# A change to a kernel

A Trainium2 kernel in raw Bass. Each change is traced through the code before it is run; then its result is given, and at the end why.

## The inputs

From the reference program:

~~~python
kernel_name = 'mk_seq_preln_d1_jaxref_r8_cb44a8'
~~~

The reference program's inputs, by name, type and shape:

~~~text
L0_attn_x: float32 [4, 1024, 128]
L0_attn_Wq: float32 [128, 128]
L0_attn_bq: float32 [128]
L0_attn_Wk: float32 [128, 128]
L0_attn_bk: float32 [128]
L0_attn_Wv: float32 [128, 128]
L0_attn_bv: float32 [128]
L0_attn_Wo: float32 [128, 128]
L0_attn_bo: float32 [128]
L0_attn_m: float32 [16]
L0_ffn_router_w: float32 [16, 128]
L0_ffn_gate_up_proj: float32 [16, 128, 256]
L0_ffn_down_proj: float32 [16, 128, 128]
L0_ffn_shared_gate_w: float32 [512, 128]
L0_ffn_shared_up_w: float32 [512, 128]
L0_ffn_shared_down_w: float32 [128, 512]
~~~

## The kernel

This version passes the check below. Parts that the changes do not touch are left out, as marked.

~~~python
from contextlib import ExitStack
import numpy as np
import concourse.bass as bass
from concourse import mybir
ALU = mybir.AluOpType
ACT = mybir.ActivationFunctionType
AX = mybir.AxisListType
F32 = mybir.dt.float32
F32R = mybir.dt.float32r
I32 = mybir.dt.int32
P = 128
def build_block(nc, x, Wq, bq, Wk, bk, Wv, bv, Wo, bo, m, router_w, gate_up, down, shared_gate, shared_up,
                shared_down, out):
    B, S, D = x.shape
    HEADS = m.shape[0]
    HD = D // HEADS
    E, _, F2 = gate_up.shape
    F = F2 // 2
    SF = shared_gate.shape[0]
    T = B * S
    NT = T // P
    TB = S // P
    Q = 4
    NQ = NT // Q
    QB = TB // Q
    KC = SF // P
    NG = -(-(NT + E - 1) // Q)
    SLOTS = NG * Q
    QKV = 3 * D
    W = D + 1
    QRING = 2
    RING = 3
    EPS = 1e-5
    C1 = 2
# ... lines 35 to 41 left out
    assert D == P and F == P and QB == 2 and NG == 12 and KC == 4 and E * REG < FAR
# ... lines 43 to 46 left out
    with ExitStack() as ctx:
        def sb(name, shape, dt=F32):
            return ctx.enter_context(nc.sbuf_tensor(name, shape, dt))
        def sem(name):
            return ctx.enter_context(nc.semaphore(name))
# ... lines 52 to 57 stand in the diff
        nm2 = sb("nm2", [P, NT])
        st2 = sb("st2", [P, NT, 6])
        mv2 = sb("mv2", [P, NT, 2])
        rs2 = sb("rs2", [P, NT])
        w_o = sb("w_o", [P, D])
        ident = sb("ident", [P, P])
        before = sb("before", [P, P])
# ... lines 65 to 71 left out
        rwT = sb("rwT", [P, E])
# ... lines 73 to 106 left out
        with ExitStack() as attention:
            def sb_a(name, shape, dt=F32):
                return attention.enter_context(nc.sbuf_tensor(name, shape, dt))
# ... lines 110 to 116 stand in the diff
            vkm = sb_a("vkm", [P, 2, D])
            wb = sb_a("wb", [P, 2, D])
            w_qkv = sb_a("w_qkv", [P, QKV])
            b_qkv = sb_a("b_qkv", [P, QKV])
            center = sb_a("center", [P, P])
            w_c = sb_a("w_c", [P, QKV])
            m_col = sb_a("m_col", [P, 1])
            m_tmp = sb_a("m_tmp", [P, 4])
            head_mask = sb_a("head_mask", [P, D])
            rw_in = sb_a("rw_in", [E, D])
# ... lines 127 to 135 left out
        xg = sb("xg", [P, SLOTS, W])
# ... lines 137 to 139 left out
        esc = sb("esc", [P, SLOTS])
        xgT = sb("xgT", [P, 2, Q * P])
        eg_act = sb("eg_act", [P, 2, Q, F])
        e_act = sb("e_act", [P, 2, Q, F])
# ... lines 144 to 146 left out
        bank = [ctx.enter_context(nc.psum_tensor(f"bank{i}", [P, 512], F32)) for i in range(4)]
        pair = ctx.enter_context(nc.psum_tensor("quad_banks", [P, 4, 512], F32))
        ps_xT, ps_qy, ps_vk, ps_log = bank
# ... lines 150 to 152 left out
        ld_x = [sem(f"ld_x{c}") for c in range(NQ)]
        ld_wg, ld_wd, ld_m = sem("ld_wg"), sem("ld_wd"), sem("ld_m")
        ld_b, ld_bo, ld_wo, ld_wa, ld_ws = sem("ld_b"), sem("ld_bo"), sem("ld_wo"), sem("ld_wa"), sem("ld_ws")
        k_col, k_id, k_pool, k_ids = sem("k_col"), sem("k_id"), sem("k_pool"), sem("k_ids")
        z_done, zero_st = sem("z_done"), sem("zero_st")
        dch = sem("dch")
        ach = sem("ach")
        m_step = sem("m_step")
        var1, std1, rstd1 = sem("var1"), sem("std1"), sem("rstd1")
        center_rdy, wc_mm, wc_rdy, bo_rdy = sem("center_rdy"), sem("wc_mm"), sem("wc_rdy"), sem("bo_rdy")
        xT_mm, xT_sb = sem("xT_mm"), sem("xT_sb")
        qkv_mm, qkv_sb, sq_done = sem("qkv_mm"), sem("qkv_sb"), sem("sq_done")
        ssum, floored, nrm, rn_rdy = sem("ssum"), sem("floored"), sem("nrm"), sem("rn_rdy")
        v_rdy, q_rdy = sem("v_rdy"), sem("q_rdy")
        vk_mm, vkm_rdy, wb_mm, wb_rdy = sem("vk_mm"), sem("vkm_rdy"), sem("wb_mm"), sem("wb_rdy")
        qT_mm, qT_sb, y_mm, x1_rdy = sem("qT_mm"), sem("qT_sb"), sem("y_mm"), sem("x1_rdy")
        var2, std2, rstd2, h_rdy = sem("var2"), sem("std2"), sem("rstd2"), sem("h_rdy")
        su_mm, su_cp, su_lo, log_mm = sem("su_mm"), sem("su_cp"), sem("su_lo"), sem("log_mm")
        hT_hi_rdy, hT_rdy = sem("hT_hi_rdy"), sem("hT_rdy")
        cnt_rdy, seen_rdy, base_mm, pos_rdy = sem("cnt_rdy"), sem("seen_rdy"), sem("base_mm"), sem("pos_rdy")
        tot_mm, cols_rdy, cols_mm, table_rdy = sem("tot_mm"), sem("cols_rdy"), sem("cols_mm"), sem("table_rdy")
        scat = [sem("scat0"), sem("scat1")]
# ... lines 175 to 181 stand in the diff
        y_st = [sem(f"y_st{i}") for i in range(YRING)]
        y_row_rdy = sem("y_row_rdy")
        back = [sem("back0"), sem("back1")]
        fin, out_st = sem("fin"), sem("out_st")
# ... lines 186 to 202 stand in the diff
        def slot_values(which, g, engine, top):
            _, vals = nc.values_load_multi_w_load_instructions(
                table_cols[0:1, which * SLOTS + g * Q:which * SLOTS + g * Q + Q], engines=(engine,), min_val=0,
# ... lines 206 to 208 left out
        def _(sp):
            for c in range(NQ):
                sp.dma_start(xres[:, Q * c:Q * c + Q, :], x_rows[:, Q * c:Q * c + Q, :]).then_inc(ld_x[c], 16)
# ... lines 212 to 226 left out
            def load(g):
# ... lines 228 to 232 left out
                for j in range(Q):
                    sp.dma_start(xg[:, g * Q + j, :], x_slots[bass.ds(first[j], P), :]).then_inc(xg_ld[g], 16)
# ... lines 235 to 249 left out
        def _(pool):
# ... lines 251 to 265 left out
            g.affine_select(out=head_mask[:], in_=head_mask[:], compare_op=ALU.is_ge, fill=0.0, base=0,
                            pattern=[[-HD, HEADS], [0, HD]], channel_multiplier=1).then_inc(k_pool, 1)
# ... lines 268 to 274 left out
            g.affine_select(out=head_mask[:], in_=head_mask[:], compare_op=ALU.is_ge, fill=0.0, base=HD - 1,
                            pattern=[[HD, HEADS], [0, HD]], channel_multiplier=-1).then_inc(k_pool, 1)
# ... lines 277 to 285 left out
            def scale_heads(c, col, r_col, done):
                pool.wait_ge(rn_rdy, c + 1)
                v = qkv[:, c % QRING, :, col:col + D].rearrange("p j (n d) -> p j n d", d=HD)
                r = rn[:, c % 2, :, r_col:r_col + HEADS].unsqueeze(3).broadcast_to([P, Q, HEADS, HD])
# ... lines 290 to 296 stand in the diff
                if c >= 1:
                    pool.wait_ge(seen_rdy, c)
                g.tensor_tensor(seen[:, c + 1], seen[:, c], incl[:, c % 2, :, Q - 1], ALU.add).then_inc(seen_rdy, 1)
            def scatter(c):
                pool.wait_ge(pos_rdy, c + 1)
                for t in tiles(c):
                    if t >= 2:
# ... lines 304 to 330 stand in the diff
            for t in range(NT):
                if t >= 2:
                    pool.wait_ge(back[t % 2], 16 * (t // 2))
                g.indirect_dma_start(out=h_rows[:, t, 0:D], out_offset=None, in_=y_slots,
# ... lines 335 to 337 left out
        def _(act):
            a = nc.scalar
            act.dma_start(m_col[:], m.unsqueeze(1).broadcast_to([HEADS, HD])).then_inc(ld_m, 16)
            for dst, src in ((w_qkv[:, 0:D], Wq), (w_qkv[:, D:2 * D], Wk), (w_qkv[:, 2 * D:QKV], Wv)):
                act.dma_start(dst, src).then_inc(ld_wa, 16)
            act.wait_ge(xT_mm, turn_no["x", 0])
            a.copy(xT[:, 0], ps_xT[:]).then_inc(xT_sb, 1)
            act.wait_ge(ld_m, 16)
            act.wait_ge(k_col, 1)
            a.activation(m_tmp[:, 0:1], m_col[:], ACT.Exp, bias=zero_col[:], scale=-1.0).then_inc(ach, 1)
            act.wait_ge(m_step, 1)
            a.activation(m_tmp[:, 3:4], m_tmp[:, 2:3], ACT.Exp, bias=zero_col[:],
                         scale=-float(np.log(S))).then_inc(ach, 1)
            def std(dst, mv, var, done, c):
# ... lines 352 to 359 stand in the diff
                last.then_inc(h_rdy, 1)
            def xT_copy(c):
                act.wait_ge(xT_mm, turn_no["x", c])
# ... lines 363 to 376 stand in the diff
                    act.wait_ge(ssum, c)
                a.activation(sq[:], qkv[:, c % QRING, :, 0:2 * D], ACT.Square).then_inc(sq_done, 1)
            def head_norms(c):
                act.wait_ge(ssum, c + 1)
                a.activation(ss[:, c % 2], ss[:, c % 2], ACT.Relu, bias=floor_neg[:], scale=1.0).then_inc(floored, 1)
                if c >= 2:
                    act.wait_ge(q_rdy, c - 1)
                act.wait_ge(floored, c + 1)
                a.activation(rn[:, c % 2], ss[:, c % 2], ACT.Sqrt, bias=floor_col[:], scale=1.0).then_inc(nrm, 1)
            def qT_copy(c):
                act.wait_ge(qT_mm, c + 1)
                if c >= RING:
                    act.wait_ge(y_mm, c - RING + 1)
                a.copy(qT[:, c % RING], ps_qy[:]).then_inc(qT_sb, 1)
            def wb_copy(b):
                act.wait_ge(wb_mm, b + 1)
                if b >= 2:
                    act.wait_ge(y_mm, QB * (b - 1))
                a.copy(wb[:, b % 2], ps_vk[:, D:2 * D]).then_inc(wb_rdy, 1)
            def weights_hi(n):
                act.wait_ge(su_mm, n + 1)
                dst = (sgT[:, 0], suT[:, 0], sdT[:], rwT[:])[n]
                a.copy(dst, setup_bank[:, 0:dst.shape[1]]).then_inc(su_cp, 1)
            def silu_shared(n):
                act.wait_ge(s_gu_mm, n + 1)
                a.activation(sg_act[:, n % 2], pair[:, 2 * (n % 2)], ACT.Silu).then_inc(s_silu, 1)
            act.wait_ge(wc_mm, 1)
# ... lines 404 to 433 stand in the diff
                act.wait_ge(table_rdy, 1)
                first = slot_values(0, 1, mybir.EngineType.Activation, E * REG - P)
                act.wait_ge(zero_st, 16)
                for landed in scat:
                    act.wait_ge(landed, 16 * NT // 2)
                for j in range(Q):
                    act.dma_start(xg[:, Q + j, :], x_slots[bass.ds(first[j], P), :]).then_inc(xg_ld[1], 16)
            def score(g):
                act.wait_ge(logit_rdy, g + 1)
                here = slice(g * Q, g * Q + Q)
                a.activation(logit_silu[:, here], logit[:, here], ACT.Silu).then_inc(logit_act, 1)
            def turned_rows(g):
# ... lines 446 to 448 left out
                a.copy(xgT[:, g % 2], ps_gT[:]).then_inc(gT_sb, 1)
            def gate(g):
# ... lines 451 to 457 stand in the diff
                    act.wait_ge(y_st[g % YRING], 16 * (g // YRING))
                a.copy(yg[:, g % YRING], ps_yg[:].rearrange("p (j d) -> p j d", d=D)).then_inc(yg_rdy, 1)
# ... lines 460 to 463 left out
            for g in range(NG + 2):
                if g < NG:
                    gate(g)
                if g + 2 < NG:
                    score(g + 2)
                if g + 1 < NG:
# ... lines 470 to 475 stand in the diff
                act.wait_ge(fin, c + 1)
                act.dma_start(out_rows[:, Q * c:Q * c + Q, :], xres[:, Q * c:Q * c + Q, :]).then_inc(out_st, 16)
        @block.vector
        def _(dve):
            v = nc.vector
            links = [0]
            def link(ins):
# ... lines 483 to 498 stand in the diff
                v.reciprocal(rs1[:, t], rs1[:, t]).then_inc(rstd1, 1)
            def h_scales(c):
                t = slice(Q * c, Q * c + Q)
                dve.wait_ge(std2, c + 1)
                link(v.reciprocal(rs2[:, t], rs2[:, t]))
                v.scalar_tensor_tensor(out=nm2[:, t], in0=mv2[:, t, 0], scalar=-1.0, in1=rs2[:, t], op0=ALU.mult,
                                       op1=ALU.mult).then_inc(rstd2, 1)
            def take_qkv(c):
                if c == 0:
                    dve.wait_ge(ld_b, 16 * 3)
                dve.wait_ge(rstd1, c + 1)
                if c >= QRING:
                    dve.wait_ge(qT_mm, c - QRING + 1)
                    dve.wait_ge(vk_mm, c - QRING + 1)
                for j, t in enumerate(tiles(c)):
                    if j % 2 == 0:
                        dve.wait_ge(qkv_mm, 2 * c + j // 2 + 1)
                    last = v.scalar_tensor_tensor(out=qkv[:, c % QRING, j, :], in0=pair[:, j, 0:QKV],
                                                  scalar=rs1[:, t:t + 1], in1=b_qkv[:], op0=ALU.mult, op1=ALU.add)
                    if j % 2:
                        last.then_inc(qkv_sb, 1)
            def head_sums(c):
                dve.wait_ge(sq_done, c + 1)
                if c >= 2:
                    dve.wait_ge(nrm, c - 1)
                v.tensor_reduce(ss[:, c % 2], sq[:].rearrange("p j (n d) -> p j n d", d=HD), AX.X, ALU.add
                                ).then_inc(ssum, 1)
            def inv_norms(c):
                dve.wait_ge(nrm, c + 1)
                v.reciprocal(rn[:, c % 2], rn[:, c % 2]).then_inc(rn_rdy, 1)
            def mask_vk(b):
                dve.wait_ge(vk_mm, QB * (b + 1))
# ... lines 531 to 549 stand in the diff
                top = h_rows[:, Q * c:Q * c + Q, D]
                link(v.tensor_reduce(top, logits, AX.X, ALU.max))
                link(v.tensor_tensor(far[:], logits, top.unsqueeze(2).broadcast_to([P, Q, E]), ALU.is_lt))
                link(v.scalar_tensor_tensor(out=far[:], in0=far[:], scalar=FAR, in1=place_of[:], op0=ALU.mult,
                                            op1=ALU.add))
                link(v.tensor_reduce(near[:], far[:], AX.X, ALU.min))
                link(v.tensor_tensor(hot[:, c].rearrange("p e t -> p t e"), far[:],
                                     near[:].unsqueeze(2).broadcast_to([P, Q, E]), ALU.is_equal))
                if c >= 2:
                    dve.wait_ge(seen_rdy, c - 1)
                v.tensor_tensor_scan(incl[:, c % 2].rearrange("p e t -> p (e t)"),
                                     run_mask[:].rearrange("p e t -> p (e t)"),
                                     hot[:, c].rearrange("p e t -> p (e t)"), 0.0, ALU.mult, ALU.add).then_inc(cnt_rdy, 1)
            def place(c):
                dve.wait_ge(base_mm, c + 1)
                base = log_bank(c)[:, 128:128 + E]
                link(v.tensor_tensor(offs[:], incl[:, c % 2], base.unsqueeze(2).broadcast_to([P, E, Q]), ALU.add))
                link(v.tensor_tensor(offs[:], offs[:], hot[:, c], ALU.mult))
                link(v.tensor_reduce(rank[:], offs[:].rearrange("p e t -> p t e"), AX.X, ALU.add))
                v.tensor_tensor(pos[:, Q * c:Q * c + Q], rank[:], near[:], ALU.add).then_inc(pos_rdy, 1)
            def slot_table():
# ... lines 571 to 598 left out
            def act_shared(n):
                dve.wait_ge(s_silu, n + 1)
                if n >= 2:
                    dve.wait_ge(s_dn_mm, n - 1)
                v.tensor_tensor(s_act[:, n % 2], pair[:, 2 * (n % 2) + 1], sg_act[:, n % 2], ALU.mult
                                ).then_inc(s_act_rdy, 1)
            def add_shared(c):
                dve.wait_ge(s_dn_mm, (c + 1) * KC)
                r = xres[:, Q * c:Q * c + Q, :]
                v.tensor_tensor(r, ps_y[c % 2][:].rearrange("p (j d) -> p j d", d=D), r, ALU.add).then_inc(y_free, 1)
            def add_experts(c):
# ... lines 610 to 613 left out
                v.tensor_tensor(r, r, h_rows[:, Q * c:Q * c + Q, 0:D], ALU.add).then_inc(fin, 1)
            v.memset(zeros[:], 0.0).then_inc(z_done, 1)
            dve.wait_ge(k_id, 1)
            v.tensor_scalar(center[:], ident[:], -1.0 / D, None, ALU.add).then_inc(center_rdy, 1)
            v.tensor_copy(ones_r[:], ones[0:2, :])
            x_stats(0)
            dve.wait_ge(ach, 1)
            link(v.tensor_scalar(m_tmp[:, 1:2], m_tmp[:, 0:1], 1.0, None, ALU.add))
            v.reciprocal(m_tmp[:, 2:3], m_tmp[:, 1:2]).then_inc(m_step, 1)
            x_stats(1)
# ... lines 624 to 626 left out
            link(v.tensor_copy(bo_top[:], bo_in[:]))
            link(v.tensor_scalar(bo_top[:].bitcast(F32), bo_top[:].bitcast(F32), two_col[:], None, ALU.mult))
# ... lines 629 to 687 stand in the diff
                    dve.wait_ge(e_dn_mm, g - 1)
                v.tensor_copy(e_actT[:, g % 2], ps_aT[:]).then_inc(aT_sb, 1)
            def score(g):
                dve.wait_ge(xg_ld[g], 16 * Q)
                here = slice(g * Q, g * Q + Q)
                link(v.tensor_tensor(logit_inv[:, here], xg[:, here, D], xg[:, here, D], ALU.mult))
                link(v.tensor_scalar(logit_inv[:, here], logit_inv[:, here], TINY, APART, ALU.is_lt, ALU.mult))
                v.tensor_tensor(logit[:, here], logit_inv[:, here], xg[:, here, D], ALU.add).then_inc(logit_rdy, 1)
                dve.wait_ge(logit_rdy, g + 1)
                link(v.reciprocal(logit_inv[:, here], logit[:, here]))
                dve.wait_ge(logit_act, g + 1)
                v.tensor_tensor(esc[:, here], logit_silu[:, here], logit_inv[:, here], ALU.mult).then_inc(esc_rdy, 1)
# ... lines 700 to 719 left out
        def _(pe):
            te = nc.tensor
            pe.wait_ge(k_id, 1)
            def center_weights():
                pe.wait_ge(center_rdy, 1)
                pe.wait_ge(ld_wa, 16 * 3)
                te.matmul(pair[:, 0, 0:QKV], center[:], w_qkv[:], start=True, stop=True).then_inc(wc_mm, 1)
            def turn(src, kind, c):
                n = turn_no[kind, c]
                if kind == "x":
                    pe.wait_ge(ld_x[c], 16)
                else:
                    pe.wait_ge(h_rdy, c + 1)
                if n > 1:
                    pe.wait_ge(xT_sb, n - 1)
                for j, t in enumerate(tiles(c)):
                    last = te.transpose(ps_xT[:, P * j:P * j + P], src[:, t, 0:D], ident[:])
                last.then_inc(xT_mm, 1)
            def project(c):
                if c == 0:
                    pe.wait_ge(wc_rdy, 1)
                pe.wait_ge(xT_sb, turn_no["x", c])
                for j in range(Q):
                    if j % 2 == 0 and c >= 1:
                        pe.wait_ge(qkv_sb, 2 * (c - 1) + j // 2 + 1)
                    last = te.matmul(pair[:, j, 0:QKV], xT[:, c % 2, P * j:P * j + P], w_c[:], start=True, stop=True)
                    if j % 2:
                        last.then_inc(qkv_mm, 1)
            def v_by_k(c):
                b, h = divmod(c, QB)
                if h == 0 and b >= 1:
                    pe.wait_ge(wb_rdy, b)
                pe.wait_ge(v_rdy, c + 1)
                for j in range(Q):
                    last = te.matmul(ps_vk[:, 0:D], qkv[:, c % QRING, j, 2 * D:QKV], qkv[:, c % QRING, j, D:2 * D],
                                     start=(h == 0 and j == 0), stop=(h == QB - 1 and j == Q - 1))
                last.then_inc(vk_mm, 1)
            def fold_wo(b):
                if b == 0:
                    pe.wait_ge(ld_wo, 16)
                pe.wait_ge(vkm_rdy, b + 1)
# ... lines 761 to 780 stand in the diff
                                     start=False, stop=(j == Q - 1))
                last.then_inc(y_mm, 1)
            def split_product(out, lhs, rhs):
                te.matmul(out, lhs[:, 0], rhs[:, 0], start=True, stop=False)
# ... lines 785 to 799 stand in the diff
                pe.wait_ge(cnt_rdy, c + 1)
                to = log_bank(c)[:, 128:128 + E]
                mine = incl[:, c % 2, :, Q - 1]
                if c == 0:
                    te.matmul(to, before[:], mine, start=True, stop=True).then_inc(base_mm, 1)
                else:
                    te.matmul(to, before[:], mine, start=True, stop=False)
                    pe.wait_ge(seen_rdy, c)
                    te.matmul(to, ones[:], seen[:, c], start=False, stop=True).then_inc(base_mm, 1)
            def count_all():
                pe.wait_ge(seen_rdy, NQ)
                pe.wait_ge(pos_rdy, NQ)
                te.matmul(ps_vk[:, 160:160 + E], ones[:], seen[:, NQ], start=True, stop=True).then_inc(tot_mm, 1)
            def turn_table():
                pe.wait_ge(cols_rdy, 1)
                te.matmul(ps_vk[0:1, 256:256 + SLOTS], slot_cols[:, 0:1], ident[:, 0:SLOTS], start=True, stop=True)
                te.matmul(ps_vk[0:1, 256 + SLOTS:256 + 2 * SLOTS], slot_cols[:, 1:2], ident[:, 0:SLOTS], start=True,
                          stop=True).then_inc(cols_mm, 1)
            def turn_weights(n):
                if n == 0:
                    pe.wait_ge(ld_ws, 16 * 4)
                else:
                    pe.wait_ge(su_cp, n)
                    pe.wait_ge(su_lo, min(n, 2))
                if n == 3:
                    last = te.transpose(setup_bank[:, 0:E], rw_in[:], ident[0:E, 0:E])
                else:
                    for k in range(KC):
                        src = (sg_in[:, k, :], su_in[:, k, :], sd_in[:, P * k:P * k + P])[n]
                        last = te.transpose(setup_bank[:, P * k:P * k + P], src, ident[:])
                last.then_inc(su_mm, 1)
            def gate_up_shared(n):
                c, k = divmod(n, KC)
                pe.wait_ge(hT_rdy, c + 1)
                if n >= 2:
                    pe.wait_ge(s_act_rdy, n - 1)
                h = hT[:, :, 512 * c:512 * c + 512]
                split_product(pair[:, 2 * (k % 2)], sgT[:, :, P * k:P * k + P], h)
                split_product(pair[:, 2 * (k % 2) + 1], suT[:, :, P * k:P * k + P], h).then_inc(s_gu_mm, 1)
            def down_shared(n):
                c, k = divmod(n, KC)
                pe.wait_ge(s_act_rdy, n + 1)
                if k == 0:
                    pe.wait_ge(y_free, max(c, 1))
                for j in range(Q):
                    here = slice(P * j, P * j + P)
                    last = te.matmul(ps_y[c % 2][:, here], s_act[:, n % 2, here], sdT[:, D * k:D * k + D],
                                     start=(k == 0 and j == 0), stop=(k == KC - 1 and j == Q - 1))
                last.then_inc(s_dn_mm, 1)
# ... lines 849 to 904 stand in the diff
                    mm = te.transpose(ps_gT[:, P * j:P * j + P], xg[:, g * Q + j, 0:D], ident[:])
                mm.then_inc(gT_mm, 1)
            def gate_up_experts(g):
                cols = slot_values(1, g, mybir.EngineType.PE, (E - 1) * D)
                pe.wait_ge(gT_sb, g + 1)
                if g >= 2:
                    pe.wait_ge(e_act_rdy, g - 1)
                for j in range(Q):
                    mm = te.matmul(gate_up_banks(g % 2)[:, j, :], xgT[:, g % 2, P * j:P * j + P],
                                   gu_cols[:, bass.ds(cols[j] * 2, F2)], start=True, stop=True)
                mm.then_inc(e_gu_mm, 1)
                return cols
            def turn_act(g):
                pe.wait_ge(e_act_rdy, g + 1)
# ... lines 919 to 923 left out
            def down_experts(g, cols):
# ... lines 925 to 927 left out
                for j in range(Q):
                    here = slice(P * j, P * j + P)
# ... lines 930 to 935 left out
            pe.wait_ge(s_act_rdy, C1 * KC)
# ... lines 937 to 966 left out
~~~

## The check

Each version is built for the chip and then run in the instruction-level simulator with its race detector on. The run must end, and the outputs must be finite and agree with the reference within bounds. A version can fail by a data race, a semaphore race, a deadlock, NaN or inf, wrong values, a read of memory that it has not written, or a refusal by the build. The simulator fills memory that was never written with NaN and refuses most reads of bytes that still belong to an earlier tile.

## Change 1, to the kernel above

~~~diff
--- before.py
+++ after.py
@@ -52,6 +52,7 @@
         xres = sb("xres", [P, NT, D])
         h_rows = sb("h_rows", [P, NT, W])
         hT = sb("hT", [P, 2, T], F32R)
+        hT_full = sb("hT_full", [P, T])
         st1 = sb("st1", [P, NT, 6])
         mv1 = sb("mv1", [P, NT, 2])
         rs1 = sb("rs1", [P, NT])
@@ -110,7 +111,6 @@
             qkv = sb_a("qkv", [P, QRING, Q, QKV])
             sq = sb_a("sq", [P, Q, 2 * D])
             xT = sb_a("xT", [P, 2, Q * P])
-            hT_raw = sb_a("hT_raw", [P, 2, Q * P])
             qT = sb_a("qT", [P, RING, Q * P])
             ss = sb_a("ss", [P, 2, Q, 2 * HEADS])
             rn = sb_a("rn", [P, 2, Q, 2 * HEADS])
@@ -175,7 +175,7 @@
         s_gu_mm, s_silu, s_act_rdy, s_dn_mm = sem("s_gu_mm"), sem("s_silu"), sem("s_act_rdy"), sem("s_dn_mm")
         y_free = sem("y_free")
         xg_ld = [sem(f"xg_ld{g}") for g in range(NG)]
-        logit_rdy, logit_act, esc_rdy, xg_rdy = sem("logit_rdy"), sem("logit_act"), sem("esc_rdy"), sem("xg_rdy")
+        logit_rdy, logit_act, esc_rdy = sem("logit_rdy"), sem("logit_act"), sem("esc_rdy")
         gT_mm, gT_sb, e_gu_mm, e_silu, e_act_rdy = (
             sem("gT_mm"), sem("gT_sb"), sem("e_gu_mm"), sem("e_silu"), sem("e_act_rdy"))
         aT_mm, aT_sb, e_dn_mm, yg_rdy = sem("aT_mm"), sem("aT_sb"), sem("e_dn_mm"), sem("yg_rdy")
@@ -186,17 +186,15 @@
         block = ctx.enter_context(nc.Block())
         def tiles(c):
             return range(Q * c, Q * c + Q)
-        STEPS = NQ + 3
-        def live(c):
-            return 0 <= c < NQ
-        def attended(s):
-            return [c for c in range(NQ) if min(c + 3, NQ + 1) == s]
-        def turned(s):
-            return [c for c in range(NQ) if min(c + 4, NQ + 2) == s]
+        attended = [[], [], [], [0], [1], [2], [3], [4, 5]]
+        routed = [[], [], [], [], [0], [1], [2], [3]]
         turns = [("x", 0), ("x", 1)]
-        for s in range(1, STEPS):
-            turns += [("h", c) for c in turned(s)] + [("x", s + 1)] * live(s + 1)
+        for s in range(1, NQ):
+            turns += [("h", c) for c in routed[s]] + [("x", s + 1)] * (s + 1 < NQ)
+        turns += [("h", c) for c in range(4, NQ)]
         turn_no = {turn: n + 1 for n, turn in enumerate(turns)}
+        q_before = {c: s for s in range(NQ) for c in attended[s]} | {6: NQ, 7: NQ}
+        y_before = [sum(len(attended[s]) for s in range(c + 1)) for c in range(NQ)]
         table_cols = table[:].rearrange("o a n -> o (a n)")
         def gate_up_banks(par):
             return pair[:, 2 * par:2 * par + 2, :].rearrange("p a (b n) -> p (a b) n", b=2)
@@ -290,7 +288,7 @@
                 g.tensor_tensor(v, v, r, ALU.mult).then_inc(done, 1)
             def hT_lo(c):
                 pool.wait_ge(hT_hi_rdy, c + 1)
-                g.tensor_tensor(hT[:, 1, 512 * c:512 * c + 512], hT_raw[:, c % 2],
+                g.tensor_tensor(hT[:, 1, 512 * c:512 * c + 512], hT_full[:, 512 * c:512 * c + 512],
                                 hT[:, 0, 512 * c:512 * c + 512].bitcast(F32), ALU.subtract).then_inc(hT_rdy, 1)
             def count(c):
                 pool.wait_ge(cnt_rdy, c + 1)
@@ -304,27 +302,24 @@
                         pool.wait_ge(scat[t % 2], 16 * (t // 2))
                     g.indirect_dma_start(out=x_slots, out_offset=bass.IndirectOffsetOnAxis(ap=pos[:, t:t + 1], axis=0),
                                          in_=h_rows[:, t, :], in_offset=None).then_inc(scat[t % 2], 16)
-            for s in range(STEPS):
-                if live(s - 1):
-                    scale_heads(s - 1, 2 * D, HEADS, v_rdy)
-                    scale_heads(s - 1, 0, 0, q_rdy)
-                for c in turned(s):
-                    hT_lo(c)
-                if live(s - 5):
-                    count(s - 5)
-                if live(s - 6):
-                    scatter(s - 6)
-            scatter(STEPS - 6)
-            for c in range(STEPS - 5, NQ):
-                count(c)
-                scatter(c)
-            def score_rows(g_no):
-                pool.wait_ge(esc_rdy, g_no + 1)
-                here = slice(g_no * Q, g_no * Q + Q)
-                g.tensor_tensor(xg[:, here, 0:D], xg[:, here, 0:D],
-                                esc[:, here].unsqueeze(2).broadcast_to([P, Q, D]), ALU.mult).then_inc(xg_rdy, 1)
-            for g_no in range(NG):
-                score_rows(g_no)
+            for s in range(NQ):
+                scale_heads(s, 2 * D, HEADS, v_rdy)
+                scale_heads(s, 0, 0, q_rdy)
+                for c in routed[s]:
+                    count(c)
+                    scatter(c)
+            count(4)
+            scatter(4)
+            hT_lo(0)
+            count(5)
+            scatter(5)
+            count(6)
+            scatter(6)
+            count(7)
+            scatter(7)
+            hT_lo(1)
+            for c in range(2, NQ):
+                hT_lo(c)
             for stored in y_st:
                 pool.wait_ge(stored, 16 * NG // YRING)
             pool.wait_ge(y_row_rdy, 1)
@@ -352,8 +347,12 @@
                 t = slice(Q * c, Q * c + Q)
                 act.wait_ge(var, c + 1)
                 a.activation(dst[:, t], mv[:, t, 1], ACT.Sqrt, bias=eps_col[:], scale=1.0).then_inc(done, 1)
+            def x1_copy(c):
+                act.wait_ge(y_mm, c + 1)
+                a.copy(xres[:, Q * c:Q * c + Q, :], ps_qy[:].rearrange("p (j d) -> p j d", d=D)).then_inc(x1_rdy, 1)
             def norm_h(c):
                 act.wait_ge(rstd2, c + 1)
+                act.wait_ge(x1_rdy, c + 1)
                 for t in tiles(c):
                     last = a.activation(h_rows[:, t, 0:D], xres[:, t, :], ACT.Identity, bias=nm2[:, t:t + 1],
                                         scale=rs2[:, t:t + 1])
@@ -363,14 +362,12 @@
                 if c >= 2:
                     act.wait_ge(qkv_mm, 2 * (c - 1))
                 a.copy(xT[:, c % 2], ps_xT[:]).then_inc(xT_sb, 1)
+            def hT_raw(c):
+                act.wait_ge(xT_mm, turn_no["h", c])
+                a.copy(hT_full[:, 512 * c:512 * c + 512], ps_xT[:]).then_inc(xT_sb, 1)
             def hT_hi(c):
-                act.wait_ge(xT_mm, turn_no["h", c])
-                if c >= 2:
-                    act.wait_ge(hT_rdy, c - 1)
-                    act.wait_ge(log_mm, c - 1)
-                a.copy(hT_raw[:, c % 2], ps_xT[:]).then_inc(xT_sb, 1)
                 act.wait_ge(xT_sb, turn_no["h", c])
-                a.copy(hT[:, 0, 512 * c:512 * c + 512], hT_raw[:, c % 2]).then_inc(hT_hi_rdy, 1)
+                a.copy(hT[:, 0, 512 * c:512 * c + 512], hT_full[:, 512 * c:512 * c + 512]).then_inc(hT_hi_rdy, 1)
             def square(c):
                 act.wait_ge(qkv_sb, 2 * (c + 1))
                 if c >= 1:
@@ -404,30 +401,39 @@
             a.copy(w_c[:], pair[:, 0, 0:QKV]).then_inc(wc_rdy, 1)
             std(rs1, mv1, var1, std1, 0)
             xT_copy(1)
-            for s in range(STEPS):
-                if live(s + 1):
+            for s in range(NQ):
+                if s + 1 < NQ:
                     std(rs1, mv1, var1, std1, s + 1)
-                for c in turned(s):
-                    hT_hi(c)
+                for c in routed[s]:
+                    hT_raw(c)
                 if 1 <= s < 5:
                     weights_hi(s - 1)
-                if live(s):
-                    square(s)
-                if live(s - 1):
+                if s >= 1:
                     qT_copy(s - 1)
-                if attended(s):
-                    std(rs2, mv2, var2, std2, attended(s)[0])
-                if s >= 1 and live(s + 1):
+                square(s)
+                if s >= 1 and s + 1 < NQ:
                     xT_copy(s + 1)
-                if live(s):
-                    head_norms(s)
-                if attended(s):
-                    norm_h(attended(s)[0])
-                if s == NQ + 1:
-                    std(rs2, mv2, var2, std2, NQ - 1)
-                    norm_h(NQ - 1)
-                if live(s - 1) and (s - 1) % 2:
-                    wb_copy((s - 1) // 2)
+                head_norms(s)
+                if s >= 2 and s % 2 == 0:
+                    wb_copy(s // 2 - 1)
+                for c in attended[s]:
+                    x1_copy(c)
+                    std(rs2, mv2, var2, std2, c)
+                    norm_h(c)
+                if s in (6, 7):
+                    hT_hi(s - 6)
+            hT_raw(4)
+            qT_copy(7)
+            wb_copy(3)
+            x1_copy(6)
+            std(rs2, mv2, var2, std2, 6)
+            hT_raw(5)
+            norm_h(6)
+            x1_copy(7)
+            std(rs2, mv2, var2, std2, 7)
+            hT_raw(6)
+            norm_h(7)
+            hT_raw(7)
             for n in range(C1 * KC):
                 silu_shared(n)
             def load_second():
@@ -451,7 +457,11 @@
                 act.wait_ge(e_gu_mm, g + 1)
                 if g >= 2:
                     act.wait_ge(e_act_rdy, g - 1)
-                a.activation(eg_act[:, g % 2], gate_up_banks(g % 2)[:, :, 0:F], ACT.Silu).then_inc(e_silu, 1)
+                act.wait_ge(esc_rdy, g + 1)
+                for j in range(Q):
+                    last = a.activation(eg_act[:, g % 2, j], gate_up_banks(g % 2)[:, j, 0:F], ACT.Silu,
+                                        scale=esc[:, g * Q + j:g * Q + j + 1])
+                last.then_inc(e_silu, 1)
             def take_y(g):
                 act.wait_ge(e_dn_mm, g + 1)
                 if g >= YRING:
@@ -470,6 +480,8 @@
                     turned_rows(g + 1)
                 if g >= 2:
                     take_y(g - 2)
+                if 1 <= g < 1 + NQ - C1:
+                    hT_hi(C1 + g - 1)
             for n in range(C1 * KC, NQ * KC):
                 silu_shared(n)
             for c in range(1, NQ, 2):
@@ -483,16 +495,16 @@
                 links[0] += 1
                 ins.then_inc(dch, 1)
                 dve.wait_ge(dch, links[0])
-            def stats(c, st, mv, done):
-                for t in tiles(c):
-                    last = v.bn_stats(st[:, t, :], xres[:, t, :])
+            def stats(c, st, mv, done, rows):
+                for j, t in enumerate(tiles(c)):
+                    last = v.bn_stats(st[:, t, :], rows[:, j, :])
                 link(last)
                 for t in tiles(c):
                     last = v.bn_aggr(mv[:, t, :], st[:, t, :])
                 last.then_inc(done, 1)
             def x_stats(c):
                 dve.wait_ge(ld_x[c], 16)
-                stats(c, st1, mv1, var1)
+                stats(c, st1, mv1, var1, xres[:, Q * c:Q * c + Q, :])
             def x_scales(c):
                 t = slice(Q * c, Q * c + Q)
                 dve.wait_ge(std1, c + 1)
@@ -531,19 +543,16 @@
                 if b >= 2:
                     dve.wait_ge(wb_mm, b - 1)
                 v.tensor_tensor(vkm[:, b % 2], ps_vk[:, 0:D], head_mask[:], ALU.mult).then_inc(vkm_rdy, 1)
-            def add_attn(c):
-                dve.wait_ge(y_mm, c + 1)
-                r = xres[:, Q * c:Q * c + Q, :]
-                v.tensor_tensor(r, ps_qy[:].rearrange("p (j d) -> p j d", d=D), r, ALU.add).then_inc(x1_rdy, 1)
+            def x1_stats(c):
                 dve.wait_ge(x1_rdy, c + 1)
-                stats(c, st2, mv2, var2)
+                stats(c, st2, mv2, var2, xres[:, Q * c:Q * c + Q, :])
             def weights_lo(n):
                 dve.wait_ge(su_cp, n + 1)
                 w = (sgT, suT)[n]
                 v.tensor_tensor(w[:, 1], setup_bank[:, 0:w.shape[2]], w[:, 0].bitcast(F32), ALU.subtract
                                 ).then_inc(su_lo, 1)
             def log_bank(c):
-                return ps_vk if c == NQ - 1 else ps_log
+                return ps_vk if c in (5, 7) else ps_log
             def choose(c):
                 dve.wait_ge(log_mm, c + 1)
                 logits = log_bank(c)[:, 0:Q * E].rearrange("p (t e) -> p t e", e=E)
@@ -629,59 +638,65 @@
             v.tensor_tensor(bo_two[:], bo_in[:].unsqueeze(1).broadcast_to([2, Q, D]),
                             bo_top[:].bitcast(F32).unsqueeze(1).broadcast_to([2, Q, D]), ALU.subtract
                             ).then_inc(bo_rdy, 1)
-            for s in range(STEPS):
-                if live(s):
-                    take_qkv(s)
+            for s in range(NQ):
+                take_qkv(s)
                 if s == 0:
                     dve.wait_ge(ach, 2)
                     dve.wait_ge(k_pool, 3)
                     link(v.tensor_scalar(head_mask[:], head_mask[:], m_tmp[:, 3:4], None, ALU.mult))
-                if attended(s):
-                    add_attn(attended(s)[0])
-                if live(s - 1) and (s - 1) % 2:
-                    mask_vk((s - 1) // 2)
-                if live(s - 5):
-                    choose(s - 5)
+                if s >= 2 and s % 2 == 0:
+                    mask_vk(s // 2 - 1)
+                if s + 2 < NQ:
+                    x_stats(s + 2)
                 if 1 <= s < 3:
                     weights_lo(s - 1)
-                if live(s):
-                    head_sums(s)
-                if live(s + 1):
+                if s + 1 < NQ:
                     x_scales(s + 1)
-                if attended(s):
-                    h_scales(attended(s)[0])
-                if s == NQ + 1:
-                    add_attn(NQ - 1)
-                    h_scales(NQ - 1)
-                if live(s - 5):
-                    place(s - 5)
-                if live(s + 2):
-                    x_stats(s + 2)
-                if live(s):
-                    inv_norms(s)
+                head_sums(s)
+                for c in routed[s]:
+                    choose(c)
+                inv_norms(s)
+                if attended[s]:
+                    x1_stats(attended[s][0])
+                for c in routed[s]:
+                    place(c)
+                for c in attended[s]:
+                    h_scales(c)
+                    if c == 4:
+                        x1_stats(5)
+            mask_vk(3)
+            choose(4)
+            place(4)
+            x1_stats(6)
+            h_scales(6)
+            choose(5)
+            x1_stats(7)
+            h_scales(7)
             v.engine_nop().then_inc(y_free, 1)
+            place(5)
+            choose(6)
+            place(6)
+            choose(7)
+            place(7)
+            act_shared(0)
+            act_shared(1)
+            slot_table()
             def shared_step(n, lo, hi):
                 if n < hi * KC:
                     act_shared(n)
                 if n >= (lo + 1) * KC and n % KC == 2:
                     add_shared(n // KC - 1)
-            for n in range(C1 * KC + 1):
-                if n == 0:
-                    choose(NQ - 2)
-                if n == 1:
-                    place(NQ - 2)
-                    choose(NQ - 1)
-                if n == 2:
-                    place(NQ - 1)
-                if n == 3:
-                    slot_table()
+            for n in range(2, C1 * KC):
                 shared_step(n, 0, C1)
             def gated(g):
                 dve.wait_ge(e_silu, g + 1)
                 if g >= 2:
                     dve.wait_ge(aT_mm, g - 1)
-                v.tensor_tensor(e_act[:, g % 2], gate_up_banks(g % 2)[:, :, F:F2], eg_act[:, g % 2], ALU.mult
-                                ).then_inc(e_act_rdy, 1)
+                for j in range(Q):
+                    last = v.scalar_tensor_tensor(out=e_act[:, g % 2, j], in0=gate_up_banks(g % 2)[:, j, F:F2],
+                                                  scalar=esc[:, g * Q + j:g * Q + j + 1], in1=eg_act[:, g % 2, j],
+                                                  op0=ALU.mult, op1=ALU.mult)
+                last.then_inc(e_act_rdy, 1)
             def turned_act(g):
                 dve.wait_ge(aT_mm, g + 1)
                 if g >= 2:
@@ -761,20 +776,22 @@
                 te.matmul(ps_vk[:, D:2 * D], vkm[:, b % 2], w_o[:], start=True, stop=True).then_inc(wb_mm, 1)
             def turn_q(c):
                 pe.wait_ge(q_rdy, c + 1)
-                if c >= 2:
-                    pe.wait_ge(x1_rdy, c - 1)
+                if y_before[c] > 0:
+                    pe.wait_ge(x1_rdy, y_before[c])
                 if c >= 1:
                     pe.wait_ge(qT_sb, c)
                 for j in range(Q):
                     last = te.transpose(ps_qy[:, P * j:P * j + P], qkv[:, c % QRING, j, 0:D], ident[:])
                 last.then_inc(qT_mm, 1)
             def attend(c):
-                pe.wait_ge(qT_sb, min(c + 2, NQ))
+                pe.wait_ge(qT_sb, q_before[c])
                 if c == 0:
                     pe.wait_ge(bo_rdy, 1)
                 else:
                     pe.wait_ge(x1_rdy, c)
                 te.matmul(ps_qy[:], ones_r[:], bo_two[:].rearrange("p j d -> p (j d)"), start=True, stop=False)
+                te.matmul(ps_qy[:], ident[:], xres[:, Q * c:Q * c + Q, :].rearrange("p j d -> p (j d)"), start=False,
+                          stop=False)
                 pe.wait_ge(wb_rdy, c // QB + 1)
                 for j in range(Q):
                     last = te.matmul(ps_qy[:, P * j:P * j + P], qT[:, c % RING, P * j:P * j + P], wb[:, c // QB % 2],
@@ -785,15 +802,20 @@
                 te.matmul(out, lhs[:, 0], rhs[:, 1], start=False, stop=False)
                 return te.matmul(out, lhs[:, 1], rhs[:, 0], start=False, stop=True)
             def log_bank(c):
-                return ps_vk if c == NQ - 1 else ps_log
+                return ps_vk if c in (5, 7) else ps_log
             def route(c):
                 pe.wait_ge(xT_sb, turn_no["h", c])
-                if c == NQ - 1:
+                if c == 0:
+                    pe.wait_ge(su_cp, 4)
+                elif c == 5:
                     pe.wait_ge(wb_rdy, NQ // QB)
-                elif c >= 1:
+                    pe.wait_ge(pos_rdy, c - 1)
+                elif c >= 6:
+                    pe.wait_ge(pos_rdy, c - 1)
+                else:
                     pe.wait_ge(pos_rdy, c)
                 for j in range(Q):
-                    last = te.matmul(log_bank(c)[:, E * j:E * j + E], hT_raw[:, c % 2, P * j:P * j + P], rwT[:],
+                    last = te.matmul(log_bank(c)[:, E * j:E * j + E], hT_full[:, P * (Q * c + j):P * (Q * c + j + 1)], rwT[:],
                                      start=True, stop=True)
                 last.then_inc(log_mm, 1)
             def count_before(c):
@@ -849,56 +871,62 @@
             turn(xres, "x", 0)
             turn(xres, "x", 1)
             center_weights()
-            for s in range(STEPS):
-                if live(s):
-                    project(s)
-                for c in attended(s):
-                    attend(c)
-                    if c == NQ - 2:
-                        turn(h_rows, "h", c - 1)
-                if s == NQ + 1:
-                    pe.wait_ge(qkv_sb, 2 * NQ)
-                    gate_up_shared(0)
-                else:
-                    for c in turned(s):
-                        turn(h_rows, "h", c)
-                if live(s - 1):
+            for s in range(NQ):
+                project(s)
+                for c in routed[s]:
+                    turn(h_rows, "h", c)
+                if s >= 1:
                     v_by_k(s - 1)
+                for c in routed[s]:
+                    route(c)
+                if s >= 1:
                     turn_q(s - 1)
-                if s >= 1 and live(s + 1):
+                if s >= 1 and s + 1 < NQ:
                     turn(xres, "x", s + 1)
                 if s < 4:
                     turn_weights(s)
-                if s == NQ:
-                    fold_wo(NQ // QB - 1)
-                if live(s - 5):
-                    count_before(s - 5)
-                for c in turned(s):
-                    if c == 0:
-                        pe.wait_ge(su_cp, 4)
-                    if s == NQ + 2 and c == NQ - 2:
-                        gate_up_shared(1)
-                    route(c)
-                if live(s) and s >= 1 and (s - 1) % 2:
-                    fold_wo((s - 1) // 2)
-            count_before(NQ - 2)
-            for n in range(C1 * KC):
-                if n >= 2:
-                    gate_up_shared(n)
-                if n == 2:
-                    count_before(NQ - 1)
-                if n == 3:
-                    count_all()
-                if n == 4:
-                    turn_table()
-                if n >= 2:
-                    down_shared(n - 2)
+                if s >= 2 and s % 2 == 0:
+                    fold_wo(s // 2 - 1)
+                if attended[s]:
+                    attend(attended[s][0])
+                for c in routed[s]:
+                    count_before(c)
+                if len(attended[s]) > 1:
+                    attend(attended[s][1])
+            turn(h_rows, "h", 4)
+            v_by_k(7)
+            turn_q(7)
+            route(4)
+            fold_wo(3)
+            turn(h_rows, "h", 5)
+            attend(6)
+            count_before(4)
+            gate_up_shared(0)
+            route(5)
+            attend(7)
+            gate_up_shared(1)
+            count_before(5)
+            turn(h_rows, "h", 6)
+            route(6)
+            turn(h_rows, "h", 7)
+            count_before(6)
+            route(7)
+            count_before(7)
+            gate_up_shared(2)
+            down_shared(0)
+            count_all()
+            gate_up_shared(3)
+            down_shared(1)
+            turn_table()
+            for n in range(4, C1 * KC):
+                gate_up_shared(n)
+                down_shared(n - 2)
             down_shared(C1 * KC - 2)
             down_shared(C1 * KC - 1)
             gu_cols = w_gu[:].rearrange("p e c -> p (e c)")
             dn_cols = w_dn[:].rearrange("p e c -> p (e c)")
             def rows_of(g):
-                pe.wait_ge(xg_rdy, g + 1)
+                pe.wait_ge(xg_ld[g], 16 * Q)
                 if g >= 1:
                     pe.wait_ge(gT_sb, g)
                 for j in range(Q):
~~~

### Trace

1. Hunks in order.
- `hT_full` [P,T] F32 is new and persistent; `hT_raw` leaves the attention scope; semaphore `xg_rdy` goes.
- `STEPS`/`live` give way to the lists `attended`, `routed`, `turns`, `q_before`, `y_before`.
- Pool: `hT_lo` reads `hT_full`; count, scatter and `hT_lo` are reordered; `score_rows` is gone.
- ACT: `x1_copy` writes `xres` from `ps_qy`; `hT_raw(c)` and `hT_hi` are split; the loop is reordered; `gate` scales by `esc`; `hT_hi(2..7)` sits in the expert loop.
- DVE: `add_attn` becomes `x1_stats`; `log_bank` is `ps_vk` for 5 and 7; `gated` multiplies by `esc`; the tail is unrolled.
- PE: `turn_q`/`attend` waits change, an identity matmul of `xres` is added, `route` waits change, the order is unrolled, `rows_of` waits on `xg_ld[g]`.

2. Sizes. P=128, Q=4, QB=2 give TB=8. NG=12 with NQ=NT/4 fits NT=32, NQ=8, E about 16, which matches lists ending at chunk 7. `hT_full` takes 16384 bytes per partition and 4096 leave the shared attention region. Many buffers are in left-out lines, so no total can be formed; the printed ones stay well under 208 KiB.

3. Turn order on `ps_xT`. `turns` is x0, x1, x2, x3, x4, then h0,x5 (s=4), h1,x6, h2,x7, h3, h4..h7. PE issues `turn(h, routed)` before `turn(x, s+1)`; ACT does `hT_raw` before `xT_copy(s+1)`. The tail is h4..h7 on both sides. Each turn waits `xT_sb` n-1, so the bank is read before it is rewritten, and the numbers agree.

4. `ps_qy`, shared by qT and y. `y_before` = [0,0,0,1,2,3,4,6]. `turn_q(3)` runs at s=4, after only attend(0): it waits `x1_rdy` 1. `turn_q(6)` at s=7 waits 4, and attend(3) was at s=6. `turn_q(7)` waits 6, after attend(4) and attend(5). In the other direction attend(0) waits `qT_sb` 3, where turn_q(2) is the third; attend(4) waits 7, attend(6) waits 8. Consecutive attends wait `x1_rdy` c. Every overwrite follows the ACT read, so no bank meeting is left.

5. The qT and wb rings. `qT_copy(3)` waits `y_mm` 1 (attend(0), s=3); `qT_copy(6)` waits 4 (attend(3), s=6); `qT_copy(7)` waits 5 and overwrites slot 1, which attend(4) used. `wb_copy(2)` at s=6 waits `y_mm` 2, attend(1) at s=4. No slot is lost early.

6. Does the residual stay right? `te.matmul(ps_qy[:], ident[:], xres[...], start=False` adds x to the bias group that began with `start=True`. That group covers 512 columns of one bank, and no other start lands in the bank before y finishes. ACT then overwrites `xres` after `y_mm`, which PE raises after reading `xres`. `x_stats(c)` on DVE finished before `var1`, which ACT awaited in `std`. `norm_h` waits `x1_rdy` on its own write, and `x1_stats` waits it too. The operands are SBUF fp32 with N=512, legal for TensorE.

7. `ps_vk` now also hosts logits of 5. `route(5)` waits `wb_rdy` 4, so ACT has read the last wb; `mask_vk(3)` preceded `fold_wo(3)`. `route(6)` into `ps_log` waits `pos_rdy` 5, place(4), the last reader there. `route(7)` waits `pos_rdy` 6, place(5). `route(0)` waits `su_cp` 4. `count_before(c)` waits `cnt_rdy`, raised after choose reads its logits. The PSUM page of the Trainium skill says two engines in one bank and quadrant at once collide; here each pair is ordered.

8. Deadlock, a middle trip s=4. PE: project(4), turn h0 (`h_rdy` 1 from ACT s=3), v_by_k(3), route(0) (hT_raw(0) and weights_hi(3), both early in ACT s=4), turn_q(3), turn x5, fold_wo(1) (mask_vk(1) early in DVE s=4), attend(1), count_before(0). DVE: head_sums needs square(4), which follows qT_copy(3), itself needing only turn_q(3). choose(0) needs route(0). x1_stats(1) needs attend(1), then place(0) needs count_before(0), which PE issues after attend(1) without awaiting ACT's norm. Pool's scatter(0) waits place(0); PE s=5 needs v_rdy 5, raised before it. The trip runs.

9. Trip s=7: PE attend(4), count_before(3), attend(5). DVE x1_stats(4), place(3), h_scales(4), x1_stats(5), h_scales(5). ACT norm_h(4) needs h_scales(4), then x1_copy(5). There is no circle.

10. Tail. PE attend(6), count_before(4), then gate_up_shared(0) awaiting `hT_rdy` 1. Pool reaches hT_lo(0) after scatter(4), needing place(4), whose base_mm 5 was just issued; hT_hi(0) was ACT s=6. route(5) needs hT_raw(5), behind std(6), behind DVE x1_stats(6), which follows place(4). x1_copy(7) follows norm_h(6), needing h_scales(6), which stands before choose(5). count_before(5) needs count(4); count_before(6) needs count(5), after hT_lo(0). gate_up_shared(2) awaits act_shared(0), after place(7), whose count_before(7) is earlier on PE. down_shared(1) awaits act_shared(1), before slot_table; count_all and turn_table then feed slot_table. gate_up_shared(4) needs hT_lo(1) after scatter(7). All advance.

11. The wait `qkv_sb, 2*NQ` is gone before gate_up_shared(0) overwrites `pair`. Is DVE's take_qkv(7) ordered? PE passed turn_q(7), which waited `q_rdy` 8, which follows rn_rdy 8, which DVE raises after take_qkv(7). Ordered transitively.

12. Attention memory reused by `xg`: loads follow all scatters, hence pos_rdy 8, log_mm 8 and attend(7). silu_shared(0) follows hT_raw(7), whose turn PE issued after attend(7), so even an `sg_act` placed in reused bytes is written after attend(7). The late hT_lo reads persistent `hT_full`.

13. Experts. Rows are unscaled now; silu(esc·g)·(esc·u) equals the former product, since both halves are linear in the row. ACT waits `esc_rdy` g+1; DVE reads `esc` after `e_silu`, so its own write has landed. `gated` has one PSUM tensor input, one SBUF input and a [P,1] scalar: legal. PE waits `xg_ld[g]` 64 before reading `xg`, which nobody rewrites. Left-out PE lines could still name `xg_rdy`; nothing printed shows it.

14. Late halves: `hT_hi(C1 + g - 1)` for g=1..6 covers 2..7, and Pool's hT_lo(2..7) comes before its `y_st` waits. ACT's silu_shared(8..) follows the loop. The dropped DVE trip n=8 did nothing: 8%4 is not 2, and 8<8 fails. `y_free` is raised earlier, yet down_shared(0) also waits `s_act_rdy` 1, after place(7) and hT_raw(7).

15. Weighing: no fault was found. The riskiest new access is ACT's write of `xres` under PE's identity matmul, closed by `act.wait_ge(y_mm, c + 1)`. What remains is left-out lines (space, bank aliases, the expert order). The forecast is a pass.

Verdict before the run: it passes the check (chance of passing: 85 in 100).

### Result

The version passed the check.

## Why change 1 passed

A near version failed with a data race:

~~~text
PsumBankConflict: PSUM bank conflict (core 0): DVE READ(bank1) and the earlier Activation READ(bank1) both use PSUM bank 1, partitions 0-31, and nothing orders them: the earlier instruction is Activation instruction #37 and engine DVE is only synchronized with Activation instructions through #36.
Prior Instruction I-873 : ACT TensorCopy wait:S[y_mm]>=1 out=[dt.float32@xres_set:[[4096, 128], [1, 512]]] in=[dt.float32@bank1_set:[[512, 128], [1, 512]]]  update:S[x1_rdy]++1
Current Instruction I-1482 : DVE BNStats wait:S[y_mm]>=1 out=[dt.float32@st2_set:[[192, 128], [1, 6]]] in=[dt.float32@bank1_set:[[512, 128], [1, 128]]] 
~~~

From that version to this one:

~~~diff
--- before.py
+++ after.py
@@ -407,8 +407,8 @@
                 for c in routed[s]:
                     hT_raw(c)
+                if 1 <= s < 5:
+                    weights_hi(s - 1)
                 if s >= 1:
                     qT_copy(s - 1)
-                if 1 <= s < 5:
-                    weights_hi(s - 1)
                 square(s)
                 if s >= 1 and s + 1 < NQ:
@@ -545,6 +545,6 @@
                 v.tensor_tensor(vkm[:, b % 2], ps_vk[:, 0:D], head_mask[:], ALU.mult).then_inc(vkm_rdy, 1)
             def x1_stats(c):
-                dve.wait_ge(y_mm, c + 1)
-                stats(c, st2, mv2, var2, ps_qy[:].rearrange("p (j d) -> p j d", d=D))
+                dve.wait_ge(x1_rdy, c + 1)
+                stats(c, st2, mv2, var2, xres[:, Q * c:Q * c + Q, :])
             def weights_lo(n):
                 dve.wait_ge(su_cp, n + 1)
@@ -779,5 +779,4 @@
                 if y_before[c] > 0:
                     pe.wait_ge(x1_rdy, y_before[c])
-                    pe.wait_ge(var2, y_before[c])
                 if c >= 1:
                     pe.wait_ge(qT_sb, c)
@@ -791,5 +790,4 @@
                 else:
                     pe.wait_ge(x1_rdy, c)
-                    pe.wait_ge(var2, c)
                 te.matmul(ps_qy[:], ones_r[:], bo_two[:].rearrange("p j d -> p (j d)"), start=True, stop=False)
                 te.matmul(ps_qy[:], ident[:], xres[:, Q * c:Q * c + Q, :].rearrange("p j d -> p (j d)"), start=False,
~~~

The place where it could most easily have broken is the end of attention. `ps_qy` (the second entry of `bank`, `bank1` in the message) is filled by PE and then read out. In this version only ACT reads the y result there: `x1_copy` waits `y_mm` and copies it into `xres`, raising `x1_rdy`. DVE's statistics begin with `dve.wait_ge(x1_rdy, c + 1)` and take their rows from `xres[:, Q * c:Q * c + Q, :]`, so DVE touches SBUF, after ACT has finished.

The near version started its statistics on `y_mm` and read `ps_qy` directly. Its message shows an ACT TensorCopy and a DVE BNStats, both waiting only `S[y_mm]>=1`, reading `bank1` with nothing between them. Both are reads. The rule is in the message and on the PSUM page of the Trainium skill: two engines on one bank and quadrant must be ordered, reads against reads included.

With DVE gone from the bank, PE's extra `var2` waits in `turn_q` and `attend` have no purpose. The `x1_rdy` waits alone cover the last reader of y before PE overwrites the bank; the unchanged `qT_sb` waits cover ACT's reads of the turned q there. `y_before` is [0,0,0,1,2,3,4,6], so `turn_q(7)` waits for six copies, after attends 0 to 5. The simulator pass does not settle what a chip does; that is not run.

The trace in hindsight. The forecast was right. For `ps_qy`, steps 4 and 6 decided it: step 4 orders every PE overwrite of `ps_qy` after the ACT read, and step 6 has `x1_stats` wait `x1_rdy` after ACT's copy to `xres`. No step here breaks the argument, but step 8's "needing only turn_q(3)" is too strong: `qT_copy(3)` also waits `y_mm` 1, as step 5 says, and attend(0) raised that a trip earlier. The recounted values agree: `q_before` 3 for chunk 0, 7 for chunk 4 and 8 for chunk 6, and `hT_hi` covering 2 to 7.

The result settles, for the simulator, the doubts left on unseen lines: the space sum in step 2, the reused attention bytes in step 12, a possible leftover `xg_rdy` in step 13, and the bank aliases and the expert order in step 15. Step 2's "E about 16" is a guess that no later step needs.

To carry over. When a result in a PSUM bank is evacuated by one engine and a second engine needs the same values, check that the two reads of the bank are ordered, or that the second waits for the evacuation and reads the SBUF copy. Two reads released by the same semaphore value still conflict on the bank.
